# A change to a kernel

A Trainium2 kernel in raw Bass. Each change is traced through the code before it is run; then its result is given, and at the end why.

## The inputs

From the reference program:

~~~python
kernel_name = 'mk_adaln_d1_jaxref_r4_9c84b6'
~~~

The reference program's inputs, by name, type and shape:

~~~text
L0_attn_X: float32 [4, 512, 512]
L0_attn_W_in: float32 [1536, 512]
L0_attn_b_in: float32 [1536]
L0_attn_W_out: float32 [512, 512]
L0_attn_b_out: float32 [512]
L0_ffn_gate_w: float32 [64, 512]
L0_ffn_gu_w: float32 [64, 256, 512]
L0_ffn_dp_w: float32 [64, 512, 128]
L0_ffn_sh_gate_w: float32 [128, 512]
L0_ffn_sh_up_w: float32 [128, 512]
L0_ffn_sh_down_w: float32 [512, 128]
L0_ffn_sh_gate1_w: float32 [1, 512]
L0_c: float32 [4, 512]
L0_wmod: float32 [512, 3072]
~~~

## The kernel

This version passes the check below. Parts that the changes do not touch are left out, as marked.

~~~python
from contextlib import ExitStack
import numpy as np
import concourse.bass as bass
from concourse import mybir
ALU = mybir.AluOpType
ACT = mybir.ActivationFunctionType
F32 = mybir.dt.float32
BF16 = mybir.dt.bfloat16
I32 = mybir.dt.int32
U32 = mybir.dt.uint32
P = 128
BATCH = 4
SEQ = 512
D = 512
KC = D // P
TPB = SEQ // P
TOKENS = BATCH * SEQ
TILES = TOKENS // P
ROT = D // 2
HALF = ROT // 2
EXPERTS = 64
TOPK = 8
INNER = 128
EV = EXPERTS + 1
GU = 2 * INNER
WROW = KC * GU + D
WSLOTS = 4
SLOT_COLS = TOKENS // P
PAIRS = TOKENS * TOPK
XW = D + EXPERTS
EXPERT_TILES = TOKENS * TOPK // P + EXPERTS
PLAN = EXPERT_TILES + 8
ROUND = 8
AHEAD = 5
YBUFS = 4
ROUNDS = EXPERT_TILES // ROUND
assert AHEAD <= ROUND == PLAN - EXPERT_TILES
DUMMY_COL = EV * SLOT_COLS
BACK = 4
BY_PE = 6
NMOD = 6
LN_EPS = 1e-5
NEG = -3.0e38
ROOT_GUESS = 1.8348545e-20
C_ID, C_TRI, C_TRI65, C_FLAT = 0, 128, 256, 256 + EV
CONSTS = C_FLAT + PLAN
class Tally:
    def __init__(self, sem, start=0):
        self.sem, self.start, self.n = sem, start, 0
    def mark(self, ins):
        ins.then_inc(self.sem, 1)
        self.n += 1
        return self.start + self.n
def build(nc, x_in, w_in, b_col, b_row, w_out, b_out, gates, experts, c_t, w_mod, tables, rope_rows,
          rope_cols, out):
    slots = nc.dram_tensor("slot_table", [P * EXPERTS * SLOT_COLS, 1], I32)
    h2_rows = nc.dram_tensor("h2_rows", [TOKENS, XW], F32)
    y_rows = nc.dram_tensor("y_rows", [PAIRS, D], F32)
    mod_rows = nc.dram_tensor("mod_rows", [BATCH, NMOD * D], F32)
    ctx = ExitStack()
    with ctx:
        def sb(name, shape, dt=F32):
            return ctx.enter_context(nc.sbuf_tensor(name, shape, dt))
        def sem(name):
            return ctx.enter_context(nc.semaphore(name))
        x = sb("x", [P, TILES * D])
        front = sb("front", [P, KC * NMOD * D])
        region = [front[:, i * KC * D:(i + 1) * KC * D] for i in range(NMOD)]
        wmod = [region[i].rearrange("p (k d) -> p k d", k=KC) for i in (0, 3, 4, 1, 2, 5)]
        hT = region[0].rearrange("p (k s) -> p k s", k=KC)
# ... lines 71 to 80 left out
        wqkv = sb("wqkv", [P, KC * 3 * D])
# ... lines 82 to 92 left out
        rows_b = sb("rows_b", [P, 2, D])
        rows_g = sb("rows_g", [P, BATCH, D])
        gate_w = sb("gate_w", [P, KC, EV])
        const = sb("const", [P, CONSTS])
        ident = const[:, C_ID:C_ID + P]
        tri_bf = sb("tri_bf", [P, P], BF16)
        ones_bf = sb("ones_bf", [P, P], BF16)
        ones1 = sb("ones1", [P, 1])
        tbl = sb("tbl", [P, DUMMY_COL + 1], I32)
        pair = sb("pair", [P, TILES, TOPK], I32)
        first_col = sb("first_col", [P, EXPERTS], I32)
        bqc = sb("bqc", [P, KC])
        cT = sb("cT", [P, KC * BATCH])
        silu_c = sb("silu_c", [P, KC * BATCH])
        firstc = sb("firstc", [P, 2 * KC * BATCH])
        secondc = sb("secondc", [P, 2 * KC * BATCH])
        stats = sb("stats", [P, TPB, 6])
        mean_var = sb("mean_var", [P, TPB, 2])
        rstd = sb("rstd", [P, TPB])
        shift = sb("shift", [P, TPB])
# ... lines 113 to 151 left out
        rounds_f = sb("rounds_f", [1, 1])
        rounds_i = sb("rounds_i", [1, 1], I32)
        xg = [front[:, i * XW:(i + 1) * XW] for i in range(ROUND)]
        gid = sb("gid", [P, ROUND], I32)
        sid = sb("sid", [P, ROUND], I32)
        wgt = sb("wgt", [P, ROUND])
        xT = [h2T[:, i, :].rearrange("p (k t) -> p k t", k=KC) for i in range(4)]
        act, inter, iT = ([region[5][:, (2 * j + i) * P:(2 * j + i + 1) * P] for i in range(2)] for j in range(3))
        yb = [region[4][:, i * D:(i + 1) * D] for i in range(YBUFS)]
        back = [(front[:, i * TOPK * D:(i + 1) * TOPK * D] if i < 3 else wqkv[:, 0:TOPK * D])
                .rearrange("p (k d) -> p k d", k=TOPK) for i in range(BACK)]
        modr = [h2[0:BATCH, 0:3, :], h2T[0:BATCH, 0:3, :]]
        bout_r = h2[0:BATCH, 3, :]
        first = [h2T[0:BATCH, 3, :], shared_inter[0:BATCH, :]]
        mod_t = [shared_w[0:BATCH, i * D:(i + 1) * D] for i in range(3)]
        bank = [ctx.enter_context(nc.psum_tensor(f"bank{i}", [P, 512], F32)) for i in range(8)]
        mod_bank = [bank[m][0:BATCH, :] for m in (0, 1, 4, 6, 7, 0)]
        s_const = sem("s_const")
        s_small = sem("s_small")
        s_wmod = [sem(f"s_wmod{i}") for i in range(NMOD)]
        s_x0 = sem("s_x0")
        s_x1 = sem("s_x1")
        s_xrest = sem("s_xrest")
        s_win = [sem("s_win_q"), sem("s_win_kv")]
        s_att = sem("s_att")
        s_late = sem("s_late")
        s_modw = sem("s_modw")
        s_rows_a = sem("s_rows_a")
        s_rows_b = sem("s_rows_b")
        s_rows_g = sem("s_rows_g")
        s_prefill = sem("s_prefill")
        s_h2w = sem("s_h2w")
        s_scat = [sem("s_scat0"), sem("s_scat1")]
        s_tbl = [sem(f"s_tbl{i}") for i in range(4)]
        s_fill = sem("s_fill")
        s_silu = sem("s_silu")
        s_mod = sem("s_mod")
        s_modv = sem("s_modv")
        s_modT = sem("s_modT")
        s_modr = sem("s_modr")
        s_first = sem("s_first")
# ... lines 193 to 255 left out
        s_sid = sem("s_sid")
# ... lines 257 to 265 left out
        s_y = sem("s_y")
        s_sc = [sem(f"s_sc{i}") for i in range(YBUFS)]
        s_fl = [[sem(f"s_fl{i}a"), sem(f"s_fl{i}b")] for i in range(BACK)]
        s_ft = sem("s_ft")
        s_fm = sem("s_fm")
        s_fo = sem("s_fo")
        s_out = sem("s_out")
        x_view = x_in.rearrange("(b i p) d -> b p i d", i=TPB, p=P)
        out_view = out.rearrange("(g p) d -> p g d", p=P)
        x_tiles = x[:, :].rearrange("p (g d) -> p g d", g=TILES)
        h2_view = h2_rows[:, 0:D].rearrange("(b i p) d -> b p i d", i=TPB, p=P)
        w_view = h2_rows[:, D:XW].rearrange("(b i p) e -> b p i e", i=TPB, p=P)
        y_view = y_rows[:, :].rearrange("(g p k) d -> g p k d", p=P, k=TOPK)
        def x_at(g):
            return x[:, bass.ds(g * D, D)]
        def mod_row(m, b):
            return mod_rows[b, m * D:(m + 1) * D].unsqueeze(0).to_broadcast([P, D])
        def apart(eng):
            eng.nop(nofuse=True)
        LAST = BATCH - 1
        HT = TPB // 2
        def finish_h2(eng, b, tiles=range(TPB)):
            eng.wait_ge(s_rows_b, 32 * (b + 1))
            eng.wait_ge(s_tpC, KC * (b + 1))
            for i in tiles:
                eng.tensor_tensor(h2[:, i, :], h2[:, i, :], rows_b[:, 0, :], ALU.mult).then_inc(s_h2m, 1)
                eng.wait_ge(s_h2m, TPB * b + i + 1)
                eng.tensor_tensor(h2[:, i, :], h2[:, i, :], rows_b[:, 1, :], ALU.add).then_inc(s_h2, 1)
        def rounds_used(eng):
            return eng.value_load(rounds_i[0:1, 0:1], min_val=0, max_val=ROUNDS - 1) + 1
        block = ctx.enter_context(nc.Block())
        @block.sync
        def _(sp):
            sp.dma_start(cT[:, :], c_t).then_inc(s_small, 16)
            sp.dma_start(bqc[:, :], b_col).then_inc(s_small, 16)
            sp.dma_start(bout_r, b_out.to_broadcast([BATCH, D])).then_inc(s_small, 16)
            def load_wmod(m):
                sp.dma_start(wmod[m], w_mod[:, :, m * D:(m + 1) * D]).then_inc(s_wmod[m], 16)
# ... lines 304 to 308 left out
            sp.dma_start(win[:, :, D:3 * D], w_in[:, :, D:3 * D]).then_inc(s_win[1], 16)
            sp.dma_start(bias_kv[:, :, :], b_row.unsqueeze(0).to_broadcast([P, 2, D])).then_inc(s_att, 16)
            sp.dma_start(kcos[:, :, :], rope_rows[0]).then_inc(s_att, 16)
            sp.dma_start(ksin[:, :, :], rope_rows[1]).then_inc(s_att, 16)
# ... lines 313 to 317 left out
            def load_rows_a(b):
                for m in range(3):
                    sp.dma_start(rows_a[:, m, :], mod_row(m, b)).then_inc(s_rows_a, 16)
            def load_rows_b(b):
                for m in range(2):
                    sp.dma_start(rows_b[:, m, :], mod_row(3 + m, b)).then_inc(s_rows_b, 16)
            def store_rows(half):
                sp.wait_ge(s_modr, half + 1)
                sp.dma_start(mod_rows[:, :].rearrange("b (m d) -> b m d", m=NMOD)[:, 3 * half:3 * half + 3, :],
                             modr[half]).then_inc(s_modw, 16)
                sp.wait_ge(s_modw, 16 * (half + 1))
# ... lines 329 to 333 left out
            for b in range(2, BATCH):
                sp.dma_start(x_tiles[:, b * TPB:(b + 1) * TPB, :], x_view[b]).then_inc(s_xrest, 16)
            store_rows(1)
            load_rows_b(0)
            for b in range(BATCH):
                sp.dma_start(rows_g[:, b, :], mod_row(5, b)).then_inc(s_rows_g, 16)
            sp.dma_start(shared_w[:, :], experts[0]).then_inc(s_shw, 16)
            sp.wait_ge(s_fill, 3)
            sp.dma_start(slots[:, :].rearrange("(p c) w -> p (c w)", p=P), tbl[:, 0:EXPERTS * SLOT_COLS]).then_inc(s_prefill, 16)
            def next_rows_a(b):
                sp.wait_ge(s_woa, KC * b)
                sp.wait_ge(s_res, TPB * b)
                load_rows_a(b)
            for b in range(BATCH):
                if b + 1 < BATCH:
                    next_rows_a(b + 1)
                sp.wait_ge(s_h2, TPB * (b + 1))
                sp.dma_start(h2_view[b], h2[:, :, :]).then_inc(s_h2w, 16)
                sp.wait_ge(s_wt, b + 1)
# ... lines 353 to 355 left out
            def load_w(e):
                slot = (e & (WSLOTS - 1)) * WROW
                sp.dma_start(wqkv[:, bass.ds(slot, WROW)], experts[bass.ds(e, 1)].rearrange("o p w -> (o p) w")).then_inc(s_w, 16)
            for e in range(1, WSLOTS + 1):
                if e > 1:
                    sp.wait_ge(s_w, 16 * (e - 1))
                load_w(e)
            for done in s_scat:
                sp.wait_ge(done, 16 * TOPK * TILES // 2)
            for i in range(4):
                n = EXPERTS * SLOT_COLS // 4
# ... lines 367 to 369 left out
            with sp.Fori(WSLOTS + 1, EV) as e:
                done = sp.value_load(cum_i[0:1, bass.ds(e - WSLOTS, 1)], min_val=1, max_val=EXPERT_TILES)
                sp.wait_ge(s_d, done)
                apart(sp)
                sp.wait_ge(s_w, 16 * e - 16)
                apart(sp)
                load_w(e)
            sp.wait_ge(s_w, 16 * EXPERTS)
            used = rounds_used(sp)
            for landed in s_sc:
                sp.wait_ge(landed, used * (16 * ROUND // YBUFS))
            apart(sp)
            def read_back(g):
                for h in range(2):
                    ks = slice(h * TOPK // 2, (h + 1) * TOPK // 2)
                    sp.dma_start(back[g % BACK][:, ks, :], y_view[g, :, ks, :]).then_inc(s_fl[g % BACK][h], 16)
            for g in range(BACK):
                read_back(g)
            for g in range(TILES):
                sp.wait_ge(s_fo, g + 1)
                if g + BACK < TILES:
                    read_back(g + BACK)
                sp.dma_start(out_view[:, g:g + 1, :], x_tiles[:, g:g + 1, :]).then_inc(s_out, 16)
            sp.wait_ge(s_out, 16 * TILES)
        @block.gpsimd
        def _(pool):
            pool.iota(tbl[:, :], pattern=[[0, DUMMY_COL + 1]], base=PAIRS, channel_multiplier=0).then_inc(s_fill, 1)
            pool.iota(pair[:, :, :], pattern=[[P * TOPK, TILES], [1, TOPK]], base=0, channel_multiplier=TOPK).then_inc(s_fill, 1)
            pool.iota(first_col[:, :], pattern=[[SLOT_COLS, EXPERTS]], base=0, channel_multiplier=0).then_inc(s_fill, 1)
            PRES = 2 * TPB
            def residual(b, tiles=range(TPB)):
                for i in tiles:
                    t = Tally(s_pres, PRES * b + 2 * i)
                    g = x_at(b * TPB + i)
                    pool.wait_ge(s_rows_a, 48 * (b + 1))
                    pool.wait_ge(s_xn, TPB * b + i + 1)
                    if i:
                        pool.wait_ge(s_res, TPB * b + i)
                    elif b:
                        pool.wait_ge(s_res, TPB * b)
                    apart(pool)
                    a = t.mark(pool.tensor_tensor(pool_t, xn[:, i, :], rows_a[:, 1, :], ALU.mult))
                    c = t.mark(pool.tensor_tensor(g, g, rows_a[:, 2, :], ALU.add))
                    pool.wait_ge(s_pres, c)
                    apart(pool)
                    pool.tensor_tensor(g, g, pool_t, ALU.add).then_inc(s_res, 1)
            def scatter(b, first, last):
                pool.wait_ge(s_place, b + 1)
                for n in range(first, last):
                    i, k = n // TOPK, n % TOPK
                    if b == LAST and n == HT * TOPK:
                        pool.wait_ge(s_place, b + 2)
                    pool.indirect_dma_start(
                        out=slots[:, :], out_offset=bass.IndirectOffsetOnAxis(ap=place[b % 2][:, i, k:k + 1], axis=0),
                        in_=pair[:, b * TPB + i, k:k + 1], in_offset=None).then_inc(s_scat[b % 2], 16)
            residual(0)
            head = 12
            for b in range(BATCH):
                if b + 1 < BATCH:
# ... lines 429 to 436 left out
                    if b == 0:
                        pool.wait_ge(s_prefill, 16)
                        pool.wait_ge(s_fill, 3)
                    scatter(b, 0, head)
                else:
# ... lines 442 to 448 left out
                    scatter(b - 1, head + 15, TOPK * TPB)
                    scatter(b, 0, TOPK * TPB)
            pool.wait_ge(s_tbl[0], 16)
            pool.wait_ge(s_plan, 2)
# ... lines 453 to 455 left out
            def gather(t, s):
                if not (isinstance(t, int) and t < ROUND):
                    pool.wait_ge(s_T, t - ROUND + 1)
                    pool.wait_ge(s_wgt, t - ROUND + 1)
                apart(pool)
                pool.indirect_dma_start(
                    out=xg[s], out_offset=None, in_=h2_rows[:, :],
                    in_offset=bass.IndirectOffsetOnAxis(ap=gid[:, s:s + 1], axis=0),
                    bounds_check=TOKENS - 1, oob_is_err=False).then_inc(s_xg[s], 16)
            def put_rows(t, s):
                pool.wait_ge(s_sid, t + 1)
                pool.wait_ge(s_y, t + 1)
                apart(pool)
                pool.indirect_dma_start(
                    out=y_rows[:, :], out_offset=bass.IndirectOffsetOnAxis(ap=sid[:, s:s + 1], axis=0),
                    in_=yb[s % YBUFS], in_offset=None, bounds_check=PAIRS - 1,
                    oob_is_err=False).then_inc(s_sc[s % YBUFS], 16)
            for n in range(AHEAD):
                pool.wait_ge(s_gid, n + 1)
                gather(n, n)
            def round_pool(r):
                for s in range(ROUND):
                    n = s + AHEAD
                    pool.wait_ge(s_gid, r * ROUND + n + 1)
                    gather(r * ROUND + n, n % ROUND)
                    put_rows(r * ROUND + s, s)
            round_pool(0)
            used = rounds_used(pool)
            with pool.Fori(1, ROUNDS) as r:
                with pool.If(r < used):
                    round_pool(r)
            for n in range(AHEAD):
                pool.wait_ge(s_xg[n], used * 16 + 16)
        @block.scalar
        def _(sc):
            sc.wait_ge(s_small, 48)
            sc.activation(silu_c[:, :], cT[:, :], ACT.Silu).then_inc(s_silu, 1)
            def norm1(b):
                sc.wait_ge(s_mv, b + 1)
                if b:
                    sc.wait_ge(s_tpA, KC * b)
                    sc.wait_ge(s_res, TPB * b)
                for i in range(TPB):
                    sc.activation(xn[:, i, :], x_at(b * TPB + i), ACT.Identity, bias=shift[:, i:i + 1],
                                  scale=rstd[:, i:i + 1]).then_inc(s_xn, 1)
            def turned_h(b, part=range(KC)):
                sc.wait_ge(s_modv, 1)
                if b:
                    sc.wait_ge(s_q, KC * b)
                for c in part:
                    sc.wait_ge(s_tpA, KC * b + c + 1)
                    at = c * BATCH + b
                    sc.activation(hT[:, c, :], bank[c % 2][:, :], ACT.Identity, bias=firstc[:, at:at + 1],
                                  scale=firstc[:, KC * BATCH + at:KC * BATCH + at + 1]).then_inc(s_hT, 1)
            def key_norms(b, tiles=range(TPB)):
                for i in tiles:
                    sc.wait_ge(s_kro, TPB * b + i + 1)
                    if i == 0 and b:
                        sc.wait_ge(s_rn, b)
                    if i == 0 and b >= 2:
                        sc.wait_ge(s_shi, b - 1)
                    if i or b:
                        sc.wait_ge(s_ksq, TPB * b + i)
                    sc.activation(square_junk, kb, ACT.Square, accum_out=ksq[:, i:i + 1]).then_inc(s_ksq, 1)
            def take_q(b, part=range(KC)):
                if b:
                    sc.wait_ge(s_o, TPB * b)
                for c in part:
                    sc.wait_ge(s_q, KC * b + c + 1)
                    sc.activation(qT[:, c, :], bank[4 + c % 2][:, :], ACT.Identity,
                                  bias=bqc[:, c:c + 1]).then_inc(s_qT, 1)
            def norm2(b):
                if b:
                    sc.wait_ge(s_h2w, 16 * b)
                sc.wait_ge(s_mv2, b + 1)
                for i in range(TPB):
                    sc.activation(h2[:, i, :], x_at(b * TPB + i), ACT.Identity, bias=shift2[:, i:i + 1],
                                  scale=rstd2[:, i:i + 1]).then_inc(s_xn2, 1)
            def turned_h2(b, part=range(KC)):
                if b:
                    sc.wait_ge(s_shg, b)
                else:
                    sc.wait_ge(s_modw, 32)
                for c in part:
                    sc.wait_ge(s_tpC, KC * b + c + 1)
                    at = c * BATCH + b
                    sc.activation(h2T[:, c, :], bank[c % 2][:, :], ACT.Identity, scale=secondc[:, at:at + 1],
                                  bias=secondc[:, KC * BATCH + at:KC * BATCH + at + 1]).then_inc(s_h2T, 1)
            def norm2_half(b, j):
                if j == 0:
                    sc.wait_ge(s_h2w, 16 * b)
                sc.wait_ge(s_mv2, b + 1 + j)
                for i in range(HT * j, HT * j + HT):
                    sc.activation(h2[:, i, :], x_at(b * TPB + i), ACT.Identity, bias=shift2[:, i:i + 1],
                                  scale=rstd2[:, i:i + 1]).then_inc(s_xn2, 1)
            def turned_h2_half(b, j):
                sc.wait_ge(s_shg, b)
                for c in range(KC):
                    sc.wait_ge(s_tpC, KC * b + 2 * j + c // 2 + 1)
                    at = c * BATCH + b
                    sc.activation(h2T[:, c, HT * P * j:HT * P * (j + 1)],
                                  bank[c // 2][:, HT * P * (c % 2):HT * P * (c % 2 + 1)], ACT.Identity,
                                  scale=secondc[:, at:at + 1],
                                  bias=secondc[:, KC * BATCH + at:KC * BATCH + at + 1]).then_inc(s_h2T, 1)
            def exponents(b):
                if b:
                    sc.wait_ge(s_wt, b)
                sc.wait_ge(s_top, b + 1)
                for i in range(TPB):
                    sc.activation(etop[:, i, :], logit[:, i, 1:EV], ACT.Exp, bias=ntop[:, i:i + 1]).then_inc(s_ex, 1)
                if b:
                    sc.wait_ge(s_gate, b)
                sc.activation(esh[:, :], logit[:, :, 0], ACT.Exp, scale=-1.0).then_inc(s_ex, 1)
            def shared_silu(b):
                sc.wait_ge(s_shg, b + 1)
                if b:
                    sc.wait_ge(s_shi, b)
                sc.wait_ge(s_ksq, TPB * min(b + 2, BATCH))
                sc.activation(shared_act[:, :], bank[2][:, :], ACT.Silu).then_inc(s_shs, 1)
# ... lines 575 to 602 left out
            def take_x(t, s):
                sc.wait_ge(s_T, t + 1)
                if not (isinstance(t, int) and t < 4):
                    sc.wait_ge(s_G, t - 3)
                sc.activation(h2T[:, s % 4, :], bank[s % 2][:, :], ACT.Copy).then_inc(s_xT, 1)
            def silu(t, s):
                sc.wait_ge(s_G, t + 1)
                if not (isinstance(t, int) and t < 2):
                    sc.wait_ge(s_in, t - 1)
                sc.activation(act[s % 2], bank[2 + s % 2][:, 0:INNER], ACT.Silu).then_inc(s_sl, 1)
            def own_pairs(t, r, s):
                col = sc.value_load(plan[0:1, 0, bass.ds(t, 1)], min_val=0, max_val=DUMMY_COL)
                if not (isinstance(t, int) and t < ROUND):
                    sc.wait_ge(s_in, t - ROUND + 1)
                    sc.wait_ge(s_sc[s % YBUFS], 16 * (ROUND // YBUFS) * r + 16 * (s // YBUFS - 1))
                e = ((col >> (SLOT_COLS.bit_length() - 1)) + (EXPERTS - 1)) & (EXPERTS - 1)
                sc.activation(wgt[:, s:s + 1], xg[s][:, bass.ds(e + D, 1)], ACT.Copy).then_inc(s_wgt, 1)
                sc.activation(sid[:, s:s + 1], tbl[:, bass.ds(col, 1)], ACT.Copy).then_inc(s_sid, 1)
            def round_act(r):
                for s in range(ROUND):
                    take_x(r * ROUND + s + 1, s + 1)
                    own_pairs(r * ROUND + s, r, s)
                    silu(r * ROUND + s, s)
            take_x(0, 0)
            sc.wait_ge(s_plan, 2)
            for i in range(4):
                sc.wait_ge(s_tbl[i], 16)
# ... lines 630 to 635 left out
        def _(ve):
            def step(t, ins):
                ve.wait_ge(t.sem, t.mark(ins))
# ... lines 639 to 642 left out
            ve.memset(seen[:, TPB, :], 0.0).then_inc(s_cst, 1)
            def one_over_root(t, n, to, last, cols=slice(0, TPB)):
                step(t, ve.tensor_scalar(to.bitcast(I32), var[:, n, cols].bitcast(I32), 1, 0x7fffffff,
                                         ALU.logical_shift_right, ALU.bitwise_xor))
                step(t, ve.tensor_scalar(to, to, ROOT_GUESS, None, ALU.mult))
                for i in range(3):
                    step(t, ve.scalar_tensor_tensor(out=corr[:, n, cols], in0=to, scalar=-0.5, in1=to, op0=ALU.mult, op1=ALU.mult))
                    step(t, ve.tensor_tensor(corr[:, n, cols], corr[:, n, cols], var[:, n, cols], ALU.mult))
                    done = ve.scalar_tensor_tensor(out=to, in0=corr[:, n, cols], scalar=1.5, in1=to, op0=ALU.add, op1=ALU.mult)
                    if last is None or i < 2:
                        step(t, done)
                    else:
                        done.then_inc(last, 1)
# ... lines 656 to 681 left out
            def away_from_zero(m, to):
                g = mod_bank[m]
                ve.wait_ge(s_mod, m + 1)
                t0.mark(ve.tensor_scalar(mod_t[0], g, 0.0, 2.0, ALU.is_ge, ALU.mult))
                step(t0, ve.tensor_scalar(mod_t[2], g, -1.0, 0.25, ALU.mult, ALU.max))
                step(t0, ve.tensor_tensor(mod_t[1], g, mod_t[2], ALU.max))
                step(t0, ve.tensor_scalar(mod_t[2], mod_t[0], -1.0, None, ALU.add))
                step(t0, ve.tensor_tensor(to, mod_t[2], mod_t[1], ALU.mult))
# ... lines 690 to 694 left out
            VA = TPB * 6 + 11
            VQ = 4 + 1
# ... lines 697 to 718 left out
            def key_roots(b):
                t = Tally(s_va, VA * b + 6 * TPB)
                ve.wait_ge(s_ksq, TPB * (b + 1))
                step(t, ve.tensor_scalar(var[:, 2, :], ksq[:, :], 1e-24, None, ALU.max))
                if b:
                    ve.wait_ge(s_rn, b)
                    ve.wait_ge(s_ar, b)
                one_over_root(t, 2, krn[:, :], s_rn)
                assert t.n == VA - 6 * TPB, t.n
# ... lines 728 to 757 left out
            VD = 5 + TPB
            def places(b):
                t = Tally(s_vd, VD * b)
                flat = lambda a: a[:, :, :].rearrange("p i e -> p (i e)")
                ve.wait_ge(s_rk, TPB * (b + 1))
                ve.wait_ge(s_fill, 3)
                step(t, ve.tensor_copy(rank_i[:, :, :], bank[6][:, 8:8 + TPB * EV].rearrange("p (i e) -> p i e", e=EV)[:, :, 1:EV]))
                ve.nop().then_inc(s_rd, 1)
# ... lines 766 to 775 left out
                if b >= 2:
                    ve.wait_ge(s_scat[b % 2], 16 * TOPK * TPB * (b // 2))
                ve.wait_ge(s_vd, c)
                ve.tensor_scalar(place[b % 2][:, :, :], ktop[:, :, :], -1.0, None, ALU.add).then_inc(s_place, 1)
# ... lines 780 to 793 left out
            VB = 3 * TPB + 12
# ... lines 795 to 807 left out
            def roots2(b):
                t = Tally(s_vb, VB * b + 3 * TPB)
                step(t, ve.tensor_scalar(var[:, 1, :], mean_var2[:, :, 1], LN_EPS, None, ALU.add))
                one_over_root(t, 1, rstd2[:, :], None)
                ve.scalar_tensor_tensor(out=shift2[:, :], in0=mean_var2[:, :, 0], scalar=-1.0,
                                        in1=rstd2[:, :], op0=ALU.mult, op1=ALU.mult).then_inc(s_mv2, 1)
                assert t.n == VB - 3 * TPB
            def roots2_half(b, j, t):
                at = slice(HT * j, HT * j + HT)
                step(t, ve.tensor_scalar(var[:, 1, at], mean_var2[:, at, 1], LN_EPS, None, ALU.add))
                one_over_root(t, 1, rstd2[:, at], None, at)
                ve.scalar_tensor_tensor(out=shift2[:, at], in0=mean_var2[:, at, 0], scalar=-1.0,
                                        in1=rstd2[:, at], op0=ALU.mult, op1=ALU.mult).then_inc(s_mv2, 1)
# ... lines 821 to 842 left out
            def places_half(b, j, t):
                at = slice(HT * j, HT * j + HT)
                ve.wait_ge(s_rk, TPB * b + HT * (j + 1))
                if j == 0:
                    ve.wait_ge(s_scat[b % 2], 16 * TOPK * TPB * (b // 2))
                step(t, ve.tensor_copy(rank_i[:, at, :],
                                       bank[6][:, 8:8 + TPB * EV].rearrange("p (i e) -> p i e", e=EV)[:, at, 1:EV]))
# ... lines 850 to 863 left out
            VC = 3 + 3 * TPB
# ... lines 865 to 886 left out
            def shared_inner(b):
                ve.wait_ge(s_shs, b + 1)
                if b:
                    ve.wait_ge(s_shd, TPB * b)
                ve.tensor_tensor(shared_inter[:, :], bank[3][:, :], shared_act[:, :], ALU.mult).then_inc(s_shi, 1)
            def shared_sum(b, tiles=range(TPB)):
                ve.wait_ge(s_rows_g, 16 * BATCH)
                for i in tiles:
                    g = b * TPB + i
                    ve.wait_ge(s_shd, g + 1)
                    if g:
                        ve.wait_ge(s_shx, g)
                    ve.scalar_tensor_tensor(out=shared_out, in0=bank[2 + i % 2][:, :], scalar=gate_sh[:, g:g + 1],
                                            in1=rows_g[:, b, :], op0=ALU.mult, op1=ALU.mult).then_inc(s_sht, 1)
                    ve.wait_ge(s_sht, g + 1)
                    ve.tensor_tensor(x_at(g), x_at(g), shared_out, ALU.add).then_inc(s_shx, 1)
            ve.wait_ge(s_att, 16 * 3)
            keys_values(0)
# ... lines 905 to 917 left out
            for b in range(BATCH):
# ... lines 919 to 936 left out
                else:
# ... lines 938 to 962 left out
                    step(t0, ve.tensor_copy(rounds_i[:, :], rounds_f[:, :]))
                    step(t0, ve.tensor_scalar(rounds_i[:, :], rounds_i[:, :], ROUND.bit_length() - 1, None, ALU.logical_shift_right))
                    ve.tensor_scalar(past[:, :], const[0:EV, C_FLAT:C_FLAT + PLAN], cum[:, 0:1], None, ALU.is_ge).then_inc(s_past, 1)
                    finish_h2(ve, b)
# ... lines 967 to 969 left out
            t0.mark(ve.tensor_tensor(plan_f[:, 0, :], bank[7][0:1, 0:PLAN], const[0:1, C_FLAT:C_FLAT + PLAN], ALU.add))
            step(t0, ve.tensor_scalar(plan_f[:, 1, :], bank[7][0:1, 256:256 + PLAN], float(EV - 1), None, ALU.min))
            step(t0, ve.tensor_scalar(plan_f[:, 0, :], plan_f[:, 0, :], float(DUMMY_COL), None, ALU.min))
            ve.tensor_copy(plan[:, 0, :], plan_f[:, 0, :]).then_inc(s_plan, 1)
            ve.tensor_copy(plan[:, 1, :], plan_f[:, 1, :]).then_inc(s_plan, 1)
            def tokens(t, n):
                col = ve.value_load(plan[0:1, 0, bass.ds(t, 1)], min_val=0, max_val=DUMMY_COL)
                if not (isinstance(t, int) and t < ROUND):
                    ve.wait_ge(s_T, t - ROUND + 1)
                ve.tensor_scalar(gid[:, n:n + 1], tbl[:, bass.ds(col, 1)], TOPK.bit_length() - 1, None,
                                 ALU.logical_shift_right).then_inc(s_gid, 1)
            def gated(t, s):
                ve.wait_ge(s_wgt, t + 1)
                ve.wait_ge(s_sl, t + 1)
                if not (isinstance(t, int) and t < 2):
                    ve.wait_ge(s_I, t - 1)
                ve.scalar_tensor_tensor(out=inter[s % 2], in0=bank[2 + s % 2][:, INNER:GU],
                                        scalar=wgt[:, s:s + 1], in1=act[s % 2],
                                        op0=ALU.mult, op1=ALU.mult).then_inc(s_in, 1)
            def take_y(t, r, s):
                ve.wait_ge(s_d, t + 1)
                if not (isinstance(t, int) and t < YBUFS):
                    ve.wait_ge(s_sc[s % YBUFS], 16 * (ROUND // YBUFS) * r + 16 * (s // YBUFS))
                ve.tensor_copy(yb[s % YBUFS], bank[4 + s % 2][:, :]).then_inc(s_y, 1)
            def take_inter(t, s):
                ve.wait_ge(s_I, t + 1)
                if not (isinstance(t, int) and t < 2):
                    ve.wait_ge(s_d, t - 1)
                ve.tensor_copy(iT[s % 2], bank[6 + s % 2][:, 0:P]).then_inc(s_iT, 1)
            def round_ve(r):
                for s in range(ROUND):
                    t = r * ROUND + s
                    if not (isinstance(t, int) and t < 2):
                        take_y(t - 2, r if s >= 2 else r - 1, (s - 2) % ROUND)
                    if not (isinstance(t, int) and t < 1):
                        take_inter(t - 1, (s - 1) % 2)
                    tokens(t + AHEAD, (s + AHEAD) % ROUND)
                    gated(t, s)
# ... lines 1008 to 1015 left out
            with ve.Fori(1, ROUNDS) as r:
                with ve.If(r < used):
                    round_ve(r)
            take_y(used * ROUND - 2, used - 1, ROUND - 2)
            take_inter(used * ROUND - 1, ROUND - 1)
            take_y(used * ROUND - 1, used - 1, ROUND - 1)
            tf = Tally(s_fm)
            for g in range(TILES):
                part = back[g % BACK]
                ve.wait_ge(s_fl[g % BACK][1], 16 * (g // BACK + 1))
                step(tf, ve.tensor_tensor(part[:, 6, :], part[:, 6, :], part[:, 7, :], ALU.add))
                ve.wait_ge(s_ft, g + 1)
                step(tf, ve.tensor_tensor(part[:, 6, :], part[:, 6, :], bank[g % BACK][:, :], ALU.add))
                step(tf, ve.tensor_tensor(part[:, 6, :], part[:, 6, :], rows_g[:, g // TPB, :], ALU.mult))
                ve.tensor_tensor(x_at(g), x_at(g), part[:, 6, :], ALU.add).then_inc(s_fo, 1)
        @block.tensor
        def _(pe):
            pe.wait_ge(s_silu, 1)
            def modulate(m):
                pe.wait_ge(s_wmod[m], 16)
                for k in range(KC):
                    mm = pe.matmul(mod_bank[m], silu_c[:, k * BATCH:(k + 1) * BATCH], wmod[m][:, k, :],
                                   start=(k == 0), stop=(k == KC - 1))
                mm.then_inc(s_mod, 1)
# ... lines 1040 to 1047 left out
            mm.then_inc(s_modT, 1)
            def turn_h(b, part=range(KC)):
                for c in part:
                    if c < 2 and b >= 2:
# ... lines 1052 to 1061 left out
            def keys_values(b, *groups):
                pe.wait_ge(s_hT, KC * (b + 1))
                if b >= 2:
                    pe.wait_ge(s_sht, TPB * (b - 1))
                for i, j in groups or [(i, j) for i in range(TPB) for j in range(2)]:
                    if i or b:
                        pe.wait_ge(s_kvr, 2 * TPB * b + 2 * (i - 1) + j + 1)
                    for k in range(KC):
                        mm = pe.matmul(bank[2 + j][:, :], hT[:, k, i * P:(i + 1) * P],
                                       win[:, k, (j + 1) * D:(j + 2) * D], start=(k == 0), stop=(k == KC - 1))
                    mm.then_inc(s_kv, 1)
            def queries(b):
                for c in range(KC):
                    if c < 2 and b:
                        pe.wait_ge(s_or, TPB * b)
                    if c >= 2:
                        pe.wait_ge(s_qT, KC * b + c - 1)
                    for k in range(KC):
                        mm = pe.matmul(bank[4 + c % 2][:, :], win[:, k, c * P:(c + 1) * P], hT[:, k, :],
                                       start=(k == 0), stop=(k == KC - 1))
                    mm.then_inc(s_q, 1)
            def sum_keys(b):
                pe.wait_ge(s_rn, b + 1)
                pe.wait_ge(s_kvp, TPB * (b + 1))
                if b:
                    pe.wait_ge(s_top, b)
                for i in range(TPB):
                    mm = pe.matmul(bank[7][0:1, :], krn[:, i:i + 1], kv[:, i, :], start=(i == 0), stop=(i == TPB - 1))
                mm.then_inc(s_ar, 1)
            def turn_sums(b):
                pe.wait_ge(s_arow, b + 1)
                pe.wait_ge(s_cst, 2)
                if b:
                    pe.wait_ge(s_woa, KC * b)
                if b >= 2:
                    pe.wait_ge(s_rd, b - 1)
                for c in range(KC):
                    mm = pe.matmul(bank[6][:, c:c + 1], arow[:, c * P:(c + 1) * P], ones1[0:1, :], start=True, stop=True)
                mm.then_inc(s_as, 1)
            def project(b, i):
                if i == 0:
                    pe.wait_ge(s_qT, KC * (b + 1))
                    pe.wait_ge(s_qro, 2 * (b + 1))
                    pe.wait_ge(s_woa, KC * (b + 1))
                if i >= 2:
                    pe.wait_ge(s_or, TPB * b + i - 1)
                for k in range(KC):
                    mm = pe.matmul(bank[4 + i % 2][:, :], qT[:, k, i * P:(i + 1) * P], woa[:, k, :],
                                   start=(k == 0), stop=(k == KC - 1))
                mm.then_inc(s_o, 1)
            def turn_h2(b, part=range(KC)):
                pe.wait_ge(s_xn2, TPB * (b + 1))
                pe.wait_ge(s_hT, KC * min(b + 2, BATCH))
                if b:
                    pe.wait_ge(s_h2T, KC * b)
                for c in part:
                    if c >= 2:
                        pe.wait_ge(s_h2T, KC * b + c - 1)
                    for i in range(TPB):
                        mm = pe.transpose(bank[c % 2][:, i * P:(i + 1) * P], h2[:, i, c * P:(c + 1) * P], ident)
                    mm.then_inc(s_tpC, 1)
            def score(b):
                pe.wait_ge(s_h2T, KC * (b + 1))
                if b:
                    pe.wait_ge(s_top, b)
                pe.wait_ge(s_arow, b + 1)
                for i in range(TPB):
                    for k in range(KC):
                        mm = pe.matmul(bank[7][:, i * EV:(i + 1) * EV], h2T[:, k, i * P:(i + 1) * P], gate_w[:, k, :],
                                       start=(k == 0), stop=(k == KC - 1))
                    mm.then_inc(s_g, 1)
            def turn_h2_half(b, j):
                pe.wait_ge(s_xn2, TPB * b + HT * (j + 1))
                pe.wait_ge(s_hT, KC * BATCH)
                pe.wait_ge(s_h2T, KC * b + KC * j)
                for c in range(KC):
                    for i in range(HT):
                        o = HT * P * (c % 2) + i * P
                        mm = pe.transpose(bank[c // 2][:, o:o + P], h2[:, HT * j + i, c * P:(c + 1) * P], ident)
                    if c % 2:
                        mm.then_inc(s_tpC, 1)
            def score_half(b, j):
                pe.wait_ge(s_h2T, KC * b + KC * (j + 1))
                pe.wait_ge(s_top, b)
                pe.wait_ge(s_arow, b + 1)
                for i in range(HT * j, HT * j + HT):
                    for k in range(KC):
                        mm = pe.matmul(bank[7][:, i * EV:(i + 1) * EV], h2T[:, k, i * P:(i + 1) * P], gate_w[:, k, :],
                                       start=(k == 0), stop=(k == KC - 1))
                    mm.then_inc(s_g, 1)
# ... lines 1152 to 1165 left out
            def shared_down(b, tiles=range(TPB)):
                pe.wait_ge(s_shi, b + 1)
                for i in tiles:
                    if i >= 2:
                        pe.wait_ge(s_sht, TPB * b + i - 1)
                    pe.matmul(bank[2 + i % 2][:, :], shared_inter[:, i * P:(i + 1) * P], shared_w[:, KC * GU:WROW],
                              start=True, stop=True).then_inc(s_shd, 1)
            def rank(b, tiles=range(TPB)):
                pe.wait_ge(s_woa, KC * (b + 1))
                if b:
                    pe.wait_ge(s_rd, b)
                for i in tiles:
                    pe.wait_ge(s_mask, TPB * b + i + 1)
                    o = bank[6][:, 8 + i * EV:8 + (i + 1) * EV]
                    pe.matmul(o, tri_bf[:, :], mask[:, i, :], start=True, stop=False)
                    pe.matmul(o, ones_bf[:, :], seen[:, i, :], start=False, stop=True).then_inc(s_rk, 1)
            turn_h(0)
            modulate(2)
# ... lines 1184 to 1246 left out
            def turn(t, r, s):
                pe.wait_ge(s_xg[s], 16 * (r + 1))
                if not (isinstance(t, int) and t < 2):
                    pe.wait_ge(s_xT, t - 1)
                for k in range(KC):
                    mm = pe.transpose(bank[s % 2][:, k * P:(k + 1) * P], xg[s][:, k * P:(k + 1) * P], ident)
                mm.then_inc(s_T, 1)
            def gate_up(t, s, w):
                for k in range(KC):
                    mm = pe.matmul(bank[2 + s % 2][:, 0:GU], xT[s % 4][:, k, :], wqkv[:, bass.ds(w + k * GU, GU)],
                                   start=(k == 0), stop=(k == KC - 1))
                mm.then_inc(s_G, 1)
            def down(t, s, w):
                pe.wait_ge(s_iT, t + 1)
                if not (isinstance(t, int) and t < 2):
                    pe.wait_ge(s_y, t - 1)
                pe.matmul(bank[4 + s % 2][:, :], iT[s % 2], wqkv[:, bass.ds(w + KC * GU, D)],
                          start=True, stop=True).then_inc(s_d, 1)
            def turn_inter(t, s):
                pe.wait_ge(s_in, t + 1)
                if not (isinstance(t, int) and t < 2):
                    pe.wait_ge(s_iT, t - 1)
                pe.transpose(bank[6 + s % 2][:, 0:P], inter[s % 2], ident).then_inc(s_I, 1)
            kept = [pe.alloc_register(n) for n in ("pe_last_at", "pe_next_at", "pe_next_loads")]
            def expert_of(t):
                e = pe.value_load(plan[0:1, 1, bass.ds(t, 1)], min_val=1, max_val=EXPERTS)
                return (e & (WSLOTS - 1)) * WROW, e * 16
# ... lines 1274 to 1296 left out
            pe.wait_ge(s_plan, 2)
            pe.wait_ge(s_shx, TILES)
            turn(0, 0, 0)
            round_pe(0)
            used = rounds_used(pe)
            with pe.Fori(1, ROUNDS) as r:
                with pe.If(r < used):
                    round_pe(r)
            end = used * ROUND
            turn_inter(end - 1, 1)
            down(end - 1, 1, pe.snap(kept[0], min_val=0, max_val=(WSLOTS - 1) * WROW))
            for g in range(TILES):
                if g >= BACK:
                    pe.wait_ge(s_fo, g - BACK + 1)
                for k in range(BY_PE):
                    if k % (TOPK // 2) == 0:
                        pe.wait_ge(s_fl[g % BACK][k // (TOPK // 2)], 16 * (g // BACK + 1))
                    mm = pe.matmul(bank[g % BACK][:, :], ident, back[g % BACK][:, k, :], start=(k == 0), stop=(k == BY_PE - 1))
                mm.then_inc(s_ft, 1)
def _constants():
    c = np.zeros((P, CONSTS), np.float32)
    c[:, C_ID:C_ID + P] = np.eye(P)
    c[:, C_TRI:C_TRI + P] = np.triu(np.ones((P, P)), 1)
    c[:EV, C_TRI65:C_TRI65 + EV] = np.triu(np.ones((EV, EV)))
    c[:, C_FLAT:C_FLAT + PLAN] = np.arange(PLAN)
    inv = (1.0 / np.float32(10000.0) ** (np.arange(0, ROT, 2, dtype=np.float32) / np.float32(ROT))).astype(np.float32)
    freqs = np.arange(SEQ, dtype=np.float32)[:, None] * inv[None, :]
    cos = np.cos(freqs.astype(np.float64)).astype(np.float32)
    sin = np.sin(freqs.astype(np.float64)).astype(np.float32)
    by_row = lambda a: np.ascontiguousarray(a.reshape(TPB, P, ROT).transpose(1, 0, 2))
    rows = np.stack([by_row(np.concatenate([cos, cos], 1)), by_row(np.concatenate([-sin, sin], 1))])
    cols = np.ascontiguousarray(np.stack([cos.T, sin.T]))
    return c, rows, cols
def _layout(i):
    g = {n: np.asarray(a) for n, a in i.items()}
    order = np.concatenate([np.arange(0, ROT, 2), np.arange(1, ROT, 2), np.arange(ROT, D)])
# ... lines 1333 to 1351 left out
def kernel(**inputs):
    import concourse.bacc as _bacc
    from concourse.bass_utils import run_bass_kernel_spmd as _run
    nc = _bacc.Bacc("TRN2", target_bir_lowering=False, num_devices=1)
    arrays, args = {}, []
    for name, a in _layout(inputs).items():
        arrays[f"in_{name}"] = a
        args.append(nc.dram_tensor(f"in_{name}", a.shape, mybir.dt.from_np(a.dtype), kind="ExternalInput").ap())
    out = nc.dram_tensor("out_dram", (TOKENS, D), F32, kind="ExternalOutput").ap()
    build(nc, *args, out)
    r = _run(nc, [arrays], core_ids=[0])
    return r.results[0]["out_dram"].reshape(BATCH, SEQ, D)
~~~

## The check

Each version is built for the chip and then run in the instruction-level simulator with its race detector on. The run must end, and the outputs must be finite and agree with the reference within bounds. A version can fail by a data race, a semaphore race, a deadlock, NaN or inf, wrong values, a read of memory that it has not written, or a refusal by the build. The simulator fills memory that was never written with NaN and refuses most reads of bytes that still belong to an earlier tile.

## Change 1, to the kernel above

~~~diff
--- before.py
+++ after.py
@@ -26,7 +26,8 @@
 WROW = KC * GU + D
 WSLOTS = 4
 SLOT_COLS = TOKENS // P
-PAIRS = TOKENS * TOPK
+ACC = 4
+ROWS = TOKENS * ACC
 XW = D + EXPERTS
 EXPERT_TILES = TOKENS * TOPK // P + EXPERTS
 PLAN = EXPERT_TILES + 8
@@ -36,8 +37,8 @@
 ROUNDS = EXPERT_TILES // ROUND
 assert AHEAD <= ROUND == PLAN - EXPERT_TILES
 DUMMY_COL = EV * SLOT_COLS
-BACK = 4
-BY_PE = 6
+BACK = 6
+BY_PE = 2
 NMOD = 6
 LN_EPS = 1e-5
 NEG = -3.0e38
@@ -55,7 +56,7 @@
           rope_cols, out):
     slots = nc.dram_tensor("slot_table", [P * EXPERTS * SLOT_COLS, 1], I32)
     h2_rows = nc.dram_tensor("h2_rows", [TOKENS, XW], F32)
-    y_rows = nc.dram_tensor("y_rows", [PAIRS, D], F32)
+    y_rows = nc.dram_tensor("y_rows", [ROWS, D], F32)
     mod_rows = nc.dram_tensor("mod_rows", [BATCH, NMOD * D], F32)
     ctx = ExitStack()
     with ctx:
@@ -100,6 +101,7 @@
         ones1 = sb("ones1", [P, 1])
         tbl = sb("tbl", [P, DUMMY_COL + 1], I32)
         pair = sb("pair", [P, TILES, TOPK], I32)
+        zeros = sb("zeros", [P, D])
         first_col = sb("first_col", [P, EXPERTS], I32)
         bqc = sb("bqc", [P, KC])
         cT = sb("cT", [P, KC * BATCH])
@@ -158,8 +160,7 @@
         xT = [h2T[:, i, :].rearrange("p (k t) -> p k t", k=KC) for i in range(4)]
         act, inter, iT = ([region[5][:, (2 * j + i) * P:(2 * j + i + 1) * P] for i in range(2)] for j in range(3))
         yb = [region[4][:, i * D:(i + 1) * D] for i in range(YBUFS)]
-        back = [(front[:, i * TOPK * D:(i + 1) * TOPK * D] if i < 3 else wqkv[:, 0:TOPK * D])
-                .rearrange("p (k d) -> p k d", k=TOPK) for i in range(BACK)]
+        back = [front[:, i * ACC * D:(i + 1) * ACC * D].rearrange("p (k d) -> p k d", k=ACC) for i in range(BACK)]
         modr = [h2[0:BATCH, 0:3, :], h2T[0:BATCH, 0:3, :]]
         bout_r = h2[0:BATCH, 3, :]
         first = [h2T[0:BATCH, 3, :], shared_inter[0:BATCH, :]]
@@ -180,6 +181,8 @@
         s_rows_b = sem("s_rows_b")
         s_rows_g = sem("s_rows_g")
         s_prefill = sem("s_prefill")
+        s_clear = sem("s_clear")
+        s_zero = sem("s_zero")
         s_h2w = sem("s_h2w")
         s_scat = [sem("s_scat0"), sem("s_scat1")]
         s_tbl = [sem(f"s_tbl{i}") for i in range(4)]
@@ -275,7 +278,7 @@
         x_tiles = x[:, :].rearrange("p (g d) -> p g d", g=TILES)
         h2_view = h2_rows[:, 0:D].rearrange("(b i p) d -> b p i d", i=TPB, p=P)
         w_view = h2_rows[:, D:XW].rearrange("(b i p) e -> b p i e", i=TPB, p=P)
-        y_view = y_rows[:, :].rearrange("(g p k) d -> g p k d", p=P, k=TOPK)
+        y_view = y_rows[:, :].rearrange("(g p k) d -> g p k d", p=P, k=ACC)
         def x_at(g):
             return x[:, bass.ds(g * D, D)]
         def mod_row(m, b):
@@ -340,6 +343,9 @@
             sp.dma_start(shared_w[:, :], experts[0]).then_inc(s_shw, 16)
             sp.wait_ge(s_fill, 3)
             sp.dma_start(slots[:, :].rearrange("(p c) w -> p (c w)", p=P), tbl[:, 0:EXPERTS * SLOT_COLS]).then_inc(s_prefill, 16)
+            sp.wait_ge(s_clear, 1)
+            for g in range(TILES):
+                sp.dma_start(y_view[g], zeros[:, :].unsqueeze(1).to_broadcast([P, ACC, D])).then_inc(s_zero, 16)
             def next_rows_a(b):
                 sp.wait_ge(s_woa, KC * b)
                 sp.wait_ge(s_res, TPB * b)
@@ -381,7 +387,7 @@
             apart(sp)
             def read_back(g):
                 for h in range(2):
-                    ks = slice(h * TOPK // 2, (h + 1) * TOPK // 2)
+                    ks = slice(h * ACC // 2, (h + 1) * ACC // 2)
                     sp.dma_start(back[g % BACK][:, ks, :], y_view[g, :, ks, :]).then_inc(s_fl[g % BACK][h], 16)
             for g in range(BACK):
                 read_back(g)
@@ -393,9 +399,10 @@
             sp.wait_ge(s_out, 16 * TILES)
         @block.gpsimd
         def _(pool):
-            pool.iota(tbl[:, :], pattern=[[0, DUMMY_COL + 1]], base=PAIRS, channel_multiplier=0).then_inc(s_fill, 1)
-            pool.iota(pair[:, :, :], pattern=[[P * TOPK, TILES], [1, TOPK]], base=0, channel_multiplier=TOPK).then_inc(s_fill, 1)
+            pool.iota(tbl[:, :], pattern=[[0, DUMMY_COL + 1]], base=ROWS, channel_multiplier=0).then_inc(s_fill, 1)
+            pool.iota(pair[:, :, :], pattern=[[P * ACC, TILES], [0, TOPK]], base=0, channel_multiplier=ACC).then_inc(s_fill, 1)
             pool.iota(first_col[:, :], pattern=[[SLOT_COLS, EXPERTS]], base=0, channel_multiplier=0).then_inc(s_fill, 1)
+            pool.memset(zeros[:, :], 0.0).then_inc(s_clear, 1)
             PRES = 2 * TPB
             def residual(b, tiles=range(TPB)):
                 for i in tiles:
@@ -462,23 +469,28 @@
                     out=xg[s], out_offset=None, in_=h2_rows[:, :],
                     in_offset=bass.IndirectOffsetOnAxis(ap=gid[:, s:s + 1], axis=0),
                     bounds_check=TOKENS - 1, oob_is_err=False).then_inc(s_xg[s], 16)
-            def put_rows(t, s):
+            def put_rows(t, r, s):
                 pool.wait_ge(s_sid, t + 1)
                 pool.wait_ge(s_y, t + 1)
+                if s >= ACC:
+                    pool.wait_ge(s_sc[(s - ACC) % YBUFS], r * (16 * ROUND // YBUFS) + 16 * ((s - ACC) // YBUFS + 1))
+                elif not isinstance(r, int):
+                    pool.wait_ge(s_sc[(s - ACC) % YBUFS], r * (16 * ROUND // YBUFS))
                 apart(pool)
                 pool.indirect_dma_start(
                     out=y_rows[:, :], out_offset=bass.IndirectOffsetOnAxis(ap=sid[:, s:s + 1], axis=0),
-                    in_=yb[s % YBUFS], in_offset=None, bounds_check=PAIRS - 1,
-                    oob_is_err=False).then_inc(s_sc[s % YBUFS], 16)
+                    in_=yb[s % YBUFS], in_offset=None, bounds_check=ROWS - 1,
+                    oob_is_err=False, compute_op=ALU.add).then_inc(s_sc[s % YBUFS], 16)
             for n in range(AHEAD):
                 pool.wait_ge(s_gid, n + 1)
                 gather(n, n)
+            pool.wait_ge(s_zero, 16 * TILES)
             def round_pool(r):
                 for s in range(ROUND):
                     n = s + AHEAD
                     pool.wait_ge(s_gid, r * ROUND + n + 1)
                     gather(r * ROUND + n, n % ROUND)
-                    put_rows(r * ROUND + s, s)
+                    put_rows(r * ROUND + s, r, s)
             round_pool(0)
             used = rounds_used(pool)
             with pool.Fori(1, ROUNDS) as r:
@@ -617,7 +629,7 @@
                     sc.wait_ge(s_sc[s % YBUFS], 16 * (ROUND // YBUFS) * r + 16 * (s // YBUFS - 1))
                 e = ((col >> (SLOT_COLS.bit_length() - 1)) + (EXPERTS - 1)) & (EXPERTS - 1)
                 sc.activation(wgt[:, s:s + 1], xg[s][:, bass.ds(e + D, 1)], ACT.Copy).then_inc(s_wgt, 1)
-                sc.activation(sid[:, s:s + 1], tbl[:, bass.ds(col, 1)], ACT.Copy).then_inc(s_sid, 1)
+                sc.activation(sid[:, s:s + 1], tbl[:, bass.ds(col, 1)], ACT.Copy, bias=float(s % ACC)).then_inc(s_sid, 1)
             def round_act(r):
                 for s in range(ROUND):
                     take_x(r * ROUND + s + 1, s + 1)
@@ -976,7 +988,7 @@
                 col = ve.value_load(plan[0:1, 0, bass.ds(t, 1)], min_val=0, max_val=DUMMY_COL)
                 if not (isinstance(t, int) and t < ROUND):
                     ve.wait_ge(s_T, t - ROUND + 1)
-                ve.tensor_scalar(gid[:, n:n + 1], tbl[:, bass.ds(col, 1)], TOPK.bit_length() - 1, None,
+                ve.tensor_scalar(gid[:, n:n + 1], tbl[:, bass.ds(col, 1)], ACC.bit_length() - 1, None,
                                  ALU.logical_shift_right).then_inc(s_gid, 1)
             def gated(t, s):
                 ve.wait_ge(s_wgt, t + 1)
@@ -1022,12 +1034,9 @@
             tf = Tally(s_fm)
             for g in range(TILES):
                 part = back[g % BACK]
-                ve.wait_ge(s_fl[g % BACK][1], 16 * (g // BACK + 1))
-                step(tf, ve.tensor_tensor(part[:, 6, :], part[:, 6, :], part[:, 7, :], ALU.add))
                 ve.wait_ge(s_ft, g + 1)
-                step(tf, ve.tensor_tensor(part[:, 6, :], part[:, 6, :], bank[g % BACK][:, :], ALU.add))
-                step(tf, ve.tensor_tensor(part[:, 6, :], part[:, 6, :], rows_g[:, g // TPB, :], ALU.mult))
-                ve.tensor_tensor(x_at(g), x_at(g), part[:, 6, :], ALU.add).then_inc(s_fo, 1)
+                step(tf, ve.tensor_tensor(part[:, 0, :], bank[g % BACK][:, :], rows_g[:, g // TPB, :], ALU.mult))
+                ve.tensor_tensor(x_at(g), x_at(g), part[:, 0, :], ALU.add).then_inc(s_fo, 1)
         @block.tensor
         def _(pe):
             pe.wait_ge(s_silu, 1)
@@ -1309,8 +1318,8 @@
                 if g >= BACK:
                     pe.wait_ge(s_fo, g - BACK + 1)
                 for k in range(BY_PE):
-                    if k % (TOPK // 2) == 0:
-                        pe.wait_ge(s_fl[g % BACK][k // (TOPK // 2)], 16 * (g // BACK + 1))
+                    if k % (ACC // 2) == 0:
+                        pe.wait_ge(s_fl[g % BACK][k // (ACC // 2)], 16 * (g // BACK + 1))
                     mm = pe.matmul(bank[g % BACK][:, :], ident, back[g % BACK][:, k, :], start=(k == 0), stop=(k == BY_PE - 1))
                 mm.then_inc(s_ft, 1)
 def _constants():
~~~

### Trace

1. Hunks in order.
- Constants: `PAIRS` goes; `ACC = 4`, `ROWS = 2048*4 = 8192`.
- `BACK` 4→6, `BY_PE` 6→2: touches the `back` views, `s_fl`, and banks 0..5.
- `y_rows` becomes [8192, 512].
- `zeros` [128, 512] is added (2 KiB per partition).
- `back` is six views of `front`, 4 rows each; `wqkv` is no longer used there.
- `s_clear` and `s_zero` are added.
- `y_view` has k=4.
- SP clears `y_rows` with 16 DMAs from `zeros`.
- `read_back` halves become 0:2 and 2:4.
- Pool: `tbl` fill is ROWS, `pair` is token*4, and `zeros` gets a memset.
- `put_rows` gains an `s_sc` wait and `compute_op=ALU.add`; a `s_zero` wait is added.
- ScalarE: `sid` gets a bias of `s % ACC`.
- VectorE: the `gid` shift is 2; the final loop loses two adds and the `s_fl[..][1]` wait.
- TensorE: the final loop's wait index uses ACC//2.

2. Indices. `pair` holds base 0 + 4*(128*tile + p), with step 0 over the eight k, so token n gives 4n. `gid` = 4n >> 2 = n. `sid` = 4n + s%4, in 0..8191. An unfilled entry is 8192: `gid` = 2048, past `TOKENS - 1`, and `sid` = 8192..8195, past `ROWS - 1`. Both are skipped by `oob_is_err=False`. The fp32 path through `ACT.Copy` holds these values exactly, being far below 2^24. A float immediate bias is an ordinary operand of an ACTIVATE according to the Trainium skill's page "ScalarE: Activation LUTs".

3. The clear. The memset of `zeros` increments `s_clear`, and SP runs `sp.wait_ge(s_clear, 1)` before it reads. Each of the 16 DMAs writes 128*4 distinct rows; only the source repeats. Pool runs `pool.wait_ge(s_zero, 16 * TILES)`, i.e. 256, before the first `put_rows`. The total of 256 needs every increment, so no partial count can satisfy it. The accumulating scatters therefore start on zeros.

4. Accumulating scatters: can two in flight meet on one row? Rows carry residue s%4, so only tiles t and t-4 can share one. For r=0, s=4 the wait is `s_sc[0] >= 0+16`, which is the first scatter on that semaphore. For r=3, s=1 the wait is `s_sc[1] >= 96`: rounds 0..2 put two scatters each on it, and the sixth is r=2, s=5, which is tile t-4. For r=3, s=7 the wait is `s_sc[3] >= 112`, the seventh, r=3, s=3. The counts agree. Repeats inside one DMA do not arise, since one tile is one expert's column and a token picks an expert once; the skipped dummies write nothing. The new wait comes after `s_y`, which needs only earlier scatters, so it makes no cycle.

5. Space for `back`. `ACC * D` = 2048 columns, six of them 12288, exactly `KC*NMOD*D`. View i is `region[i]`. `back[4]` covers `yb` and `back[5]` covers `act`, `inter` and `iT`. SP waits `landed >= used*32` on all four `s_sc` before the first `read_back`. Every scatter has then read its `yb`, and each scatter followed `s_y`, hence `down`, hence `iT` and `inter`. Trailing gathers into `xg` are of tiles at or past `used*ROUND`; whether all of them are dummies depends on the plan lines partly left out, and the same columns of `front` lie under views 0..2.

6. Banks 4 and 5 are new in the last loop. `bank[4]` was last written by `down` and read by `take_y`. TensorE's matmul at g=4 waits `s_fl[4][0] >= 16`, whose DMA was issued after all `s_sc` counts, which follow every `s_y`. At g=6, `s_fo >= 1` covers VectorE's read of bank 0. No bank conflict follows.

7. The last loop on TensorE. `for k in range(BY_PE)` gives k=0 and k=1. `k % (ACC // 2) == 0` holds at k=0 only, so the only wait is `s_fl[g % 6][0] >= 16*(g//6 + 1)`. The matmuls sum `back[..][:, 0, :]` and `[:, 1, :]`. Does another place add rows 2 and 3? VectorE now has `part[:, 0, :] = bank * rows_g`, then `x_at(g) += part[:, 0, :]`. The removed adds are not replaced. Rows 2 and 3 are read from DRAM into `back[..][:, 2:4, :]` and never used. Tiles with s%4 equal to 2 or 3 (s = 2, 3, 6, 7, half of every round) put their expert outputs there, so those contributions are missing from the output. That is a finite error on every schedule.

8. Who waits for half 1? `read_back(g)` issues h=0 on `s_fl[i][0]` and h=1 on `s_fl[i][1]`. The old VectorE line `ve.wait_ge(s_fl[g % BACK][1], ...)` was removed, and TensorE's `k // 2` is 0 for k=0, so index 1 is reached by no printed wait of the final phase. SP's own gate is `sp.wait_ge(s_fo, g + 1)`.

9. Trips. g=0: SP has issued `back[0][:, 0:2, :]` and `back[0][:, 2:4, :]`. TensorE waits only for the first; `s_ft` and then `s_fo` reach 1. SP then calls `read_back(6)`, which writes `back[0][:, 0:2, :]` and `back[0][:, 2:4, :]` again. For half 0 the order holds: DMA, `s_fl[0][0]`, matmul, `s_ft`, VectorE's write to row 0, `s_fo`, new DMA. For half 1, the DMA of g=0 may still be writing `[:, 2:4, :]` when the DMA of g=6 is issued. g=9 does the same with `read_back(15)` into `back[3]`. Ten pairs are affected, g=0..9 with g+6.

10. Does being issued from the same SP queue order the pair? The Trainium skill's page "DMA: Bandwidth & Descriptors" says that descriptors on one engine start in order but may finish their writes out of order, that nothing orders DMAs across the 16 engines, and that the completion semaphore is the ordering an author has. Could half 0's semaphore stand in? The h=0 DMA was issued before h=1, so its completion says nothing about h=1. Nothing else on the path from `s_fl[0][0]` to `s_fo` touches half 1. These are two unordered writes of the same SBUF bytes.

11. Semaphore check in the same place: `s_fl[i][0]` gets its second increment only after `s_fo`, which follows the first wait, so counts of 16, 32 and 48 are met unambiguously. `s_fl[i][1]` has no waiter to mislead. SP's end needs `s_out >= 256`, which `s_fo` supplies, so nothing hangs.

12. Weighing. Two faults stand. The dropped rows 2 and 3 give wrong finite values, seen once outputs are compared. The unordered double write of `back[i][:, 2:4, :]` is present from `read_back(6)` on, and the race detector works while the run goes on, before any comparison. The forecast is a data race first; should the detector treat one queue's DMAs as ordered, wrong values would be met instead.

Verdict before the run: it fails with a data race (chance of passing: 2 in 100).

### Result

The version failed with a data race.

~~~text
RaceCondition: Single-core race (core 0)
WRITE(front) without proper synchronization with prior op WRITE(front) that updates s_fl0b to 16, but this WRITE only waited on s_fl0b >= 0. Both are SDMA packets (numbered per (queue, engine) ring, over the whole run, in the order their producers registered them): prior is packets on HWDGE queue of SP (qSPDynamicHW) engines 0,1,2,3,4,5,6,7,8,9,10,11,12,13,14,15 (#144 on engine 0); current is packets on HWDGE queue of SP (qSPDynamicHW) engines 0,1,2,3,4,5,6,7,8,9,10,11,12,13,14,15 (#156 on engine 0): same ring (engine 0), but no packet from #144 up to (not including) #156 carries DMB or WB, an [cut]
Prior Instruction I-224 :  SP DMACopy out=[dt.float32@front_set+1024:[[12288, 128], [1, 1024]]] in=[dt.float32@y_rows_set+1024:[[2048, 128], [1, 1024]]] queue=qSPDynamicHW mode=Copy oob_is_err=True cce_op=AluOpType.bypass single_packet=False ant_dge_precooked=True  update:S[s_fl0b]+=16
Current Instruction I-237 :  SP DMACopy out=[dt.float32@front_set+1024:[[12288, 128], [1, 1024]]] in=[dt.float32@y_rows_set+1573888:[[2048, 128], [1, 1024]]] queue=qSPDynamicHW mode=Copy oob_is_err=True cce_op=AluOpType.bypass single_packet=False ant_dge_precooked=True  update:S[s_fl0b]+=16
~~~

## Trying a fix

Steps 7 to 9 found it: I-224 and I-237 are `read_back(0)` and `read_back(6)`, half 1, on `s_fl0b`; `front` offset 1024 is `back[0][:, 2:4, :]`. `BY_PE = 2` skips that half's wait and rows. TensorE must sum all four, supplying both the wait and sum.

~~~diff
--- before.py
+++ after.py
@@ -39,5 +39,5 @@
 DUMMY_COL = EV * SLOT_COLS
 BACK = 6
-BY_PE = 2
+BY_PE = 4
 NMOD = 6
 LN_EPS = 1e-5
~~~

TensorE now waits at k=0 and k=2, on `s_fl[..][0]` and `s_fl[..][1]`, before `s_ft`; `s_fo` then orders `read_back(g + BACK)` after both loads and all four reads. Rows 2 and 3 enter the sum, so the dropped outputs return. Space and semaphore counts stay unchanged. A wrong value hidden behind the race remains possible, but the index arithmetic holds and the run already got past the first accumulating scatters. Chance of passing: 92 in 100.

The patched version passed the check.

The run confirms that with `BY_PE = 4` the build, the race detector and the output comparison all pass; the patched version was not run on a chip. The patch cures the fault: the added wait is followed by matmuls that use rows 2 and 3, so it is not surplus order. It gives up part of the change, the cut to two TensorE matmuls per tile, which becomes four. The try's "TensorE must sum all four" is too strict: VectorE could wait on `s_fl[..][1]` and add rows 2 and 3, as it waited and added rows 6 and 7 before the change.

## Why change 1 failed

A write into a buffer must be ordered after an earlier DMA's write into the same bytes. By the Trainium skill's page "DMA: Bandwidth & Descriptors", one ring does not order two writes; the completion semaphore does.

Before the change, VectorE's wait and TensorE's wait at k=4 covered half 1.

The unordered writes are real on a chip, though no printed line of the failing version reads those bytes after the read-back.

The trace in hindsight. Steps 7 to 10 decided it, and they hold.

Step 4 is false in "only tiles t and t-4 can share one": t-8 and earlier tiles of equal s%4 can share a row too. The chain of waits still orders them.

Step 5 leaves the trailing gathers to left-out plan lines; the run of the patched version reports no fault there.

The result settles step 12's doubt: the detector does not order a later DMA's write after an earlier DMA's write merely because both are on one queue. The failing run ended before the output comparison that would have shown step 7's dropped rows. The patched version lacks that fault too, since `BY_PE` equals `ACC` and all four rows are summed. The two faults of step 12 thus had one source, and one constant mended both.

To carry over. When a change shrinks a loop that carries semaphore waits, or removes a consumer, list every DMA semaphore of each reused buffer and find for each a remaining wait that proves its DMA's write complete and is ordered before the next DMA into the same bytes. Also check that every row the result needs is still summed, in that loop or elsewhere.
